# A change to a kernel

A Trainium2 kernel in raw Bass. Each change is traced through the code before it is run; then its result is given, and at the end why.

## The inputs

From the reference program:

~~~python
kernel_name = 'mk_adaln_d1_jaxref_r4_ba4b26'
_drawn_inputs = setup_inputs
def setup_inputs(seed: int=0):
    np.random.seed(seed)
    _w = jnp.asarray
    def _L0_attn_setup():
        import jax, jax.numpy as jnp
        import numpy as np
        NUM_HEADS = 16
        key = jax.random.key(seed)
        k1, k2, k3, k4 = jax.random.split(key, 4)
        B, N, D = (4, 512, 256)
        inputs = jax.random.normal(k1, (B, N, D), dtype=jnp.float32)
        w_in = jax.random.normal(k2, (3 * D, D), dtype=jnp.float32) * D ** (-0.5)
        w_out = jax.random.normal(k3, (D, D), dtype=jnp.float32) * D ** (-0.5)
        b_out = jax.random.normal(k4, (D,), dtype=jnp.float32) * 0.02
        return {'inputs': inputs, 'w_in': w_in, 'w_out': w_out, 'b_out': b_out}
    _L0_attn_in = _L0_attn_setup()
    def _L0_ffn_setup():
        import jax, jax.numpy as jnp
        import numpy as np
        DIM = 256
        def _reference_tuple_inner(x, W_r, W_k, W_v, mu_r, mu_k):
            B, T, C = x.shape
            x_prev = jnp.concatenate([jnp.zeros((B, 1, C), x.dtype), x[:, :-1, :]], axis=1)
            xr = mu_r * x + (1.0 - mu_r) * x_prev
            xk = mu_k * x + (1.0 - mu_k) * x_prev
            r = jax.nn.sigmoid(jnp.einsum('btc,dc->btd', xr, W_r))
            k = jnp.einsum('btc,dc->btd', xk, W_k)
            k_act = jnp.square(jax.nn.relu(k))
            out = r * jnp.einsum('btc,dc->btd', k_act, W_v)
            new_state = x[:, -1, :]
            return (out, new_state)
        key = jax.random.key(seed)
        ks = jax.random.split(key, 6)
        B, T, C = (8, 512, DIM)
        x = jax.random.normal(ks[0], (B, T, C), dtype=jnp.float32)
        s = 1.0 / np.sqrt(C)
        W_r = jax.random.uniform(ks[1], (C, C), jnp.float32, -s, s)
        W_k = jax.random.uniform(ks[2], (C, C), jnp.float32, -s, s)
        W_v = jax.random.uniform(ks[3], (C, C), jnp.float32, -s, s)
        mu_r = jax.random.uniform(ks[4], (C,), jnp.float32)
        mu_k = jax.random.uniform(ks[5], (C,), jnp.float32)
        return {'x': x, 'W_r': W_r, 'W_k': W_k, 'W_v': W_v, 'mu_r': mu_r, 'mu_k': mu_k}
    _L0_ffn_in = _L0_ffn_setup()
    _L0_c = _w((lambda *s: np.random.randn(*s).astype(np.float32) * 0.05)(8, 256))
    _L0_wmod = _w((lambda *s: np.random.randn(*s).astype(np.float32) * 0.05)(256, 6 * 256) * 256 ** (-0.5))
    _d = {'L0_attn_inputs': _L0_attn_in['inputs'], 'L0_attn_w_in': _L0_attn_in['w_in'], 'L0_attn_w_out': _L0_attn_in['w_out'], 'L0_attn_b_out': _L0_attn_in['b_out'], 'L0_ffn_W_r': _L0_ffn_in['W_r'], 'L0_ffn_W_k': _L0_ffn_in['W_k'], 'L0_ffn_W_v': _L0_ffn_in['W_v'], 'L0_ffn_mu_r': _L0_ffn_in['mu_r'], 'L0_ffn_mu_k': _L0_ffn_in['mu_k'], 'L0_c': _L0_c, 'L0_wmod': _L0_wmod}
    _x0 = _d['L0_attn_inputs']
    _d['L0_attn_inputs'] = jax.random.normal(jax.random.fold_in(jax.random.key(seed), 1), (8, 1024, 256), dtype=_x0.dtype)
    del _x0
    return _d
def setup_inputs(seed=0):
    import zlib
    import numpy as np
    out = dict(_drawn_inputs(seed))
    spreads = {}
    factors = {'L0_attn_b_out': 25.454,
     'L0_ffn_W_r': 8.0,
     'L0_ffn_W_k': 3.02,
     'L0_ffn_W_v': 2.769,
     'L0_ffn_mu_r': 8.0,
     'L0_ffn_mu_k': 5.006}
    for name, (base, spread) in spreads.items():
        noise = np.random.default_rng([zlib.crc32(name.encode()), seed]).standard_normal(out[name].shape)
        drawn = base * np.exp(spread * noise) if base else spread * noise
        out[name] = jnp.asarray(drawn.astype(out[name].dtype))
    for name, factor in factors.items():
        out[name] = (out[name] * factor).astype(out[name].dtype)
    return out
~~~

## The kernel

This version passes the check below. Parts that the changes do not touch are left out, as marked.

~~~python
from contextlib import ExitStack
import concourse.bass as bass
from concourse import mybir
F32 = mybir.dt.float32
F32R = mybir.dt.float32r
BF16 = mybir.dt.bfloat16
I32 = mybir.dt.int32
ALU = mybir.AluOpType
ACT = mybir.ActivationFunctionType
AX_X = mybir.AxisListType.X
P = 128
B, N, D, H = 8, 1024, 256, 16
HD = D // H
KC = D // P
NT = N // P
G = 4
HALF = 512
QT = 256
STEPS = 12
EPS = 1e-5
SCALE = float(HD) ** -0.5
MASKED = -3.0e38
Q_PARTS = (0, 0, 0, 1, 1, 2)
K_PARTS = (0, 1, 2, 0, 1, 0)
ROWS = len(Q_PARTS) * HD
MROWS = 3
# ... lines 27 to 32 stand in the diff
        spans = [(0, P * (i + 1))] if i < 4 else [(0, HALF), (HALF, P * (i + 1))]
        for second, (k0, k1) in enumerate(spans):
            width = k1 - k0
            heads = min(G, HALF // width)
            heads = 1 if heads == 3 else heads
            units += [(i, range(h, h + heads), k0, k1, second) for h in range(0, G, heads)]
# ... lines 39 to 49 stand in the diff
BACK_STEPS = dict(zip(BACK_UNITS, (2, 5, 9, 10, 13)))
BACK_END = 15
TAIL_LAG = 5
W_QK, W_V, W_O, W_R, W_K, W_F = 0, 1024, 1536, 2048, 2560, 3072
W_ALL = 3584
def build(nc, x, w_in_t, w_out_t, b_out, w_r_t, w_k_t, w_v_t, mu_r, mu_k, c_t, wmod, out):
    x_tiles = x.rearrange("b (t p) c -> b p t c", p=P)
    out_tiles = out.rearrange("b (t p) c -> b p t c", p=P)
    def wait(eng, sem, value):
        if not (isinstance(value, int) and value <= 0):
            eng.wait_ge(sem, value)
    with ExitStack() as ctx:
        def sb(name, shape, dt=F32):
            return ctx.enter_context(nc.sbuf_tensor(name, shape, dt))
        def ps(name, shape, dt=F32):
            return ctx.enter_context(nc.psum_tensor(name, shape, dt))
        def sem(name):
            return ctx.enter_context(nc.semaphore(name))
        passed = {name: sem(f"passed_{name}") for name in ("sp", "pool", "dve")}
        def wait_apart(eng, name, semaphore, value):
# ... lines 70 to 77 stand in the diff
        w_hi = sb("w_hi", [P, W_ALL], F32R)
        w_lo = sb("w_lo", [P, W_ALL], F32R)
# ... lines 80 to 85 left out
        mod_t = sb("mod_t", [P, B * 8])
# ... lines 87 to 90 left out
        q_stack = [sb(f"q_stack{i}", [ROWS + MROWS, G, N], BF16) for i in range(2)]
        k_stack = [sb(f"k_stack{i}", [ROWS + MROWS, G, N], BF16) for i in range(2)]
        q_parts = [sb(f"q_part{i}", [P, N], BF16) for i in range(3)]
        k_parts = [sb(f"k_part{i}", [P, N], BF16) for i in range(3)]
        qk_rest = sb("qk_rest", [P, HALF])
        v_ones = sb("v_ones", [P, NT, H, HD, 2])
        weights = sb("weights", [P, 2, G, HALF])
# ... lines 98 to 138 left out
        recip_rows = [nc.dram_tensor(f"recip_rows{i}", (H, HALF), F32, kind="Internal").ap() for i in range(2)]
# ... lines 140 to 147 left out
        mod_ready = sem("mod_ready")
        gates_done = sem("gates_done")
# ... lines 150 to 156 stand in the diff
        max_split = sem("max_split")
        max_placed = [sem(f"max_placed{i}") for i in range(2)]
        cols_ready = sem("cols_ready")
        exp_done = sem("exp_done")
# ... lines 161 to 181 left out
        parts_done = sem("parts_done")
# ... lines 183 to 209 left out
        wmod_sb = weights[:].rearrange("p a h n -> p (a h n)")[:, 0:KC * 6 * D].rearrange("p (k n) -> p k n", k=KC)
# ... lines 211 to 218 left out
        def attends(kind):
            return kind in ("start", "second", "mid", "last")
        def fronts(kind):
            return kind in ("first", "start", "second", "mid")
        def backs(kind):
            return kind in ("second", "mid", "last", "drain")
        def has_rows(kind, s):
            return fronts(kind) if s == G - 1 else attends(kind)
        def has_late(kind, s):
            return backs(kind) if s == 0 else attends(kind)
        def pipeline(eng, body):
# ... lines 230 to 235 left out
            body(B, "drain")
        def timeline(b, kind):
            if kind == "drain":
                for t in range((G - 1) * TAIL_LAG + BACK_END):
                    at = [(b - 1, G - 1, t + STEPS)] + [(b, s, t - TAIL_LAG * s) for s in range(G)]
                    yield 0, t, [(bb, s, u) for bb, s, u in at if 0 <= u < BACK_END]
                return
            for s in range(G):
                for t in range(STEPS):
                    at = []
                    if s > 0 and backs(kind):
                        at.append((b, s - 1, t + STEPS))
                    if s == 0 and kind in ("mid", "last"):
                        at.append((b - 1, G - 1, t + STEPS))
# ... lines 250 to 257 stand in the diff
            return b * (UNITS * G) + (UNITS * (s + 1) + u)
        def quarters(b, s):
            return b * G + (s - G)
        def front_unit(b, kind, s, t):
            if s == 0 and attends(kind):
# ... lines 263 to 275 left out
        def back_unit(bb, s, u):
            for name, step in BACK_STEPS.items():
                if u == step:
                    return name, quarters(bb, s) + 1
            return None
        def dense_units(b, kind):
            units = []
# ... lines 283 to 291 left out
        BEFORE = {"start": "first", "second": "start", "mid": "second", "last": "mid", "drain": "last"}
        def gaps(t):
            first, n = sum(PER_STEP[:t]), PER_STEP[t]
            out = [[] for _ in range(5)]
            for k in range(n):
                out[k * 5 // n].append(first + k)
            return out
# ... lines 299 to 302 left out
        def _(sp):
# ... lines 304 to 307 left out
            sp.dma_start(wmod_sb, wmod.rearrange("(k p) n -> p k n", p=P)).then_inc(small_loaded, 16)
            sp.dma_start(c_sb.rearrange("p (k b) -> p k b", k=KC),
                         c_t.rearrange("(k p) b -> p k b", p=P)).then_inc(small_loaded, 16)
            with nc.allow_non_contiguous_dma("two short columns"):
                sp.dma_start(mus[:, 0, :], mu_r.rearrange("(k p) -> p k", p=P)).then_inc(small_loaded, 16)
                sp.dma_start(mus[:, 1, :], mu_k.rearrange("(k p) -> p k", p=P)).then_inc(small_loaded, 16)
            sp.dma_start(b_rows, b_out.rearrange("(a n) -> a n", a=1).partition_broadcast(B)
                         .rearrange("q a n -> q (a n)")).then_inc(small_loaded, 16)
            sp.wait_ge(gates_done, 1)
            sp.dma_start(gate_rows, gate_out.rearrange("p a n -> p (a n)")).then_inc(gate_stored, 16)
            sp.wait_ge(gate_stored, 16)
# ... lines 319 to 333 stand in the diff
                sp.dma_start(att[64 * (s % 2):64 * (s % 2) + 64, s // 2, cols],
                             val_out[half][0:P:2, :]).then_inc(att_placed[half], 16)
                sp.dma_start(sums[half][32 * s:32 * s + 32, :],
                             val_out[half][1:P:32, :]).then_inc(att_placed[half], 16)
            def spread_recips(b, half):
                hold(recip_done, b * 2 + (half + 1))
                sp.dma_start(recip_rows[half].rearrange("h n -> (h n)").rearrange("(p n) -> p n", p=P),
                             sums[half][:]).then_inc(recip_stored[half], 16)
                hold(recip_stored[half], b * 16 + 16)
                hold(att_done, b * 2 + half)
                for c in range(KC):
                    rows = recip_rows[half][8 * c:8 * c + 1, :]
                    sp.dma_start(recips[:, c, :], bass.AP(tensor=rows.tensor, offset=rows.offset,
                                                          ap=[[HALF, 8], [0, HD], [1, HALF]])
                                 ).then_inc(recip_in[half], 16)
            def load_residual(b, s):
                if isinstance(b, int) and b == B:
                    hold(val_done, val_index(b, 0, 0) - 1)
                    sp.dma_start(xq_tail[s], x_tiles[b - 1, :, 2 * s:2 * s + 2, :]).then_inc(xq_tail_in[s], 16)
# ... lines 353 to 356 left out
            def load_gates(b):
                hold(x1_done, quarters(b, 0))
                sp.dma_start(gates_att[:].rearrange("p a n -> p (a n)"),
                             gate_rows[bass.ds(b - 1, 1), 0:2 * D].partition_broadcast(P)).then_inc(gates_att_in, 16)
            def load_mix_gate(b):
                hold(out_done, quarters(b, 0))
                sp.dma_start(gates_mix[:], gate_rows[bass.ds(b - 1, 1), 2 * D:3 * D].partition_broadcast(P)
                             ).then_inc(gates_mix_in, 16)
# ... lines 365 to 371 stand in the diff
                        for quarter in range(G) if kind == "drain" else [s]:
                            load_residual(b, quarter)
                    if has_late(kind, s):
                        if s == 1:
                            hold(att_done, b * 2)
                        if s == 0:
# ... lines 378 to 383 stand in the diff
                    if attends(kind):
                        hold(max_done, unit_index(b, s - 1, MT1) + 1)
# ... lines 386 to 391 stand in the diff
                    if attends(kind):
                        if s == 0:
                            hold(att_done, b * 2 - 1)
                        place_values(b, s, 0)
                    if has_rows(kind, s):
                        hold(max_done, unit_index(b, s, MT0) + 1)
# ... lines 398 to 403 stand in the diff
            for i in range(2):
                sp.wait_ge(out_stored[i], 16 * 2 * (B - 1))
            sp.wait_ge(out_stored_tail, 16 * G)
        @block.gpsimd
        def _(pool):
# ... lines 409 to 422 left out
            def rstd(var, mv, out_t, mv_done, var_done, rstd_done, count):
                wait_apart(pool, "pool", mv_done, count)
                nc.gpsimd.tensor_scalar(var[:], mv[:, :, 1], EPS, None, ALU.add).then_inc(var_done, 1)
# ... lines 426 to 432 stand in the diff
            def front(b, kind, s, t):
# ... lines 434 to 441 stand in the diff
                    nc.gpsimd.tensor_tensor(side[2][:, cols], qk_rest[:], side[1][:, cols],
                                            ALU.subtract).then_inc(parts_done, 1)
                if unit and unit[0] == "transposed":
                    _, k, count = unit
                    cols = slice(QT * k, QT * (k + 1))
                    pool.wait_ge(free["transposed"], count)
                    nc.gpsimd.tensor_tensor(h_lo[:, :, cols], h_full[:], h_hi[:, :, cols].bitcast(F32),
                                            ALU.subtract).then_inc(h_lo_done, 1)
                if s == 1 and fronts(kind) and t + 2 in T_STEPS:
                    k = T_STEPS.index(t + 2)
                    rstd(var_a, mv_a, rstd_a, mv_a_done, var_a_done, rstd_a_done, b * 4 + (4 + k + 1))
            def back(b, s, u):
# ... lines 454 to 470 left out
                if u == 6:
                    now, before = h2[s % 2], h2[1 - s % 2]
# ... lines 473 to 475 left out
                    else:
                        nc.gpsimd.tensor_copy(now[:, :, 0:1], before[:, :, QT:QT + 1]).then_inc(prev_col_done, 1)
# ... lines 478 to 481 left out
                if u == 8:
                    wait(pool, ready["key"], q)
# ... lines 484 to 502 left out
            def body(b, kind):
                for s, t, at in timeline(b, kind):
# ... lines 505 to 507 left out
                    for item in at:
                        back(*item)
            pipeline(nc.gpsimd, body)
        @block.scalar
        def _(act):
            act.wait_ge(w_loaded, 96)
            nc.scalar.activation(w_hi[:], w_raw, ACT.Copy).then_inc(w_hi_done, 1)
# ... lines 515 to 527 stand in the diff
                nc.scalar.activation(val_out[half][:], val_ps[:], ACT.Copy).then_inc(val_copied, 1)
            def front(b, kind, s, t):
                unit = front_unit(b, kind, s, t)
                if not unit:
                    return
                name, k, count = unit
                act.wait_ge(ready[name], count)
                if name == "v":
                    if k == 0:
                        wait(act, val_done, val_index(b, 0, 0))
                    nc.scalar.activation(v_ones[:, 2 * k:2 * k + 2, :, :, 0],
                                         dense_ps[:].rearrange("p a (h d) -> p a h d", h=H), ACT.Copy
                                         ).then_inc(free["v"], 1)
# ... lines 541 to 549 stand in the diff
                        act.wait_ge(mod_a_done, b + 2)
                    wait(act, h_lo_done, count - 1)
                    for c in range(KC):
                        nc.scalar.activation(h_full[:, c, :], dense_ps[:, c, :], ACT.Identity,
                                             bias=mod_front[:, c:c + 1], scale=mod_front[:, 2 + c:3 + c])
                    for c in range(KC):
                        last = nc.scalar.activation(h_hi[:, c, QT * k:QT * (k + 1)], dense_ps[:, c, :],
                                                    ACT.Identity, bias=mod_front[:, c:c + 1],
                                                    scale=mod_front[:, 2 + c:3 + c])
                    last.then_inc(free["transposed"], 1)
            def back(b, s, u):
                q = quarters(b, s)
                if u == 1:
                    act.wait_ge(att_done, b * 2 - (1 if s < 2 else 0))
                    wait(act, ready["out"], q)
                    nc.scalar.activation(o_hi[:], att_n[:, :, QT * s:QT * (s + 1)], ACT.Copy).then_inc(o_hi_done, 1)
                if u == 6:
                    act.wait_ge(ready["norm"], q + 1)
                    if s == 0:
                        act.wait_ge(mod_c_done, b)
                    for c in range(KC):
                        last = nc.scalar.activation(h2[s % 2][:, c, 1:1 + QT], dense_ps[:, c, :], ACT.Identity,
                                                    bias=mod_back[:, c:c + 1], scale=mod_back[:, 2 + c:3 + c])
                    last.then_inc(free["norm"], 1)
                if u == 8:
                    wait(act, ready["key"], q)
                    for m in range(2):
                        act.wait_ge(mixed_done, q * 2 + (m + 1))
                        nc.scalar.activation(mix_hi[:, m], mixed[:, m], ACT.Copy).then_inc(mix_hi_done, 1)
                if u == 10:
                    act.wait_ge(ready["recept"], q + 1)
                    wait(act, free["value"], q)
                    nc.scalar.activation(recept[:], dense_ps[:], ACT.Tanh, scale=0.5).then_inc(free["recept"], 1)
                if u == 11:
                    act.wait_ge(ready["key"], q + 1)
                    nc.scalar.activation(k_relu[:], dense_ps[:], ACT.Relu).then_inc(free["key"], 1)
                    act.wait_ge(free["key"], q + 1)
                    wait(act, ready["value"], q)
                    nc.scalar.activation(k_sq[:], k_relu[:], ACT.Square)
# ... lines 589 to 600 stand in the diff
                        copy_values(b, s, 0)
                    front(b, kind, s, t)
            pipeline(nc.scalar, body)
        @block.vector
        def _(dve):
            for i in range(2):
                nc.vector.memset(k_stack[i][ROWS:ROWS + MROWS, :, :], 1.0)
# ... lines 608 to 610 left out
            nc.vector.scalar_tensor_tensor(c_silu, c_tanh, 1.0, c_sb, ALU.add, ALU.mult).then_inc(setup_chain, 1)
            dve.wait_ge(setup_chain, 1)
# ... lines 613 to 619 stand in the diff
                last = nc.vector.tensor_scalar(mods[:, :, i:i + 2], mods[:, :, i:i + 2], 1.0, None, ALU.add)
            last.then_inc(setup_done, 1)
            gate_in = dense_flat[0:B, :]
# ... lines 623 to 639 left out
            dve.wait_ge(gate_stored, 16)
            nc.vector.memset(zero_col[:], 0.0).then_inc(setup_done, 1)
# ... lines 642 to 648 stand in the diff
                    wait(dve, max_placed[half], (b * G + (s + 1)) * 48)
                    nc.vector.tensor_copy(max_rows[half][:], bank[:].bitcast(BF16)[0:3 * G, 0:HALF]
                                          ).then_inc(max_done, 1)
# ... lines 652 to 654 left out
                nc.vector.reduce_max(dest, bank[:, 0:len(heads) * (k1 - k0)].rearrange(
                    "p (h k) -> p h k", h=len(heads)), AX_X).then_inc(max_done, 1)
                if u == FIRST_HALF - 1:
# ... lines 658 to 660 left out
            def split_max(b, s, half, upto):
                chain = b * (7 * G) + (7 * (s + 1) + 3 * half)
                dve.wait_ge(max_done, upto)
                src = max_a[:, 4 * half:4 * half + 4]
                parts = max_parts[half]
# ... lines 666 to 669 left out
                nc.vector.tensor_scalar(parts[:, :, 0:G], src, -1.0, None, ALU.mult).then_inc(max_chain, 1)
# ... lines 671 to 674 left out
                nc.vector.tensor_copy(parts[:, :, G:2 * G], max_rest[:]).then_inc(max_chain, 1)
# ... lines 676 to 692 left out
            def front(b, kind, s, t):
# ... lines 694 to 697 left out
                if t + 1 in T_STEPS:
                    k = T_STEPS.index(t + 1)
                    wait(dve, ready["transposed"], b * 4 + (4 + k))
# ... lines 701 to 707 left out
                                    b * 4 + (4 + k + 1))
            def rest_of_qk(b, kind, s, t):
# ... lines 710 to 720 stand in the diff
                nc.vector.reciprocal(sums[half][:], sums[half][:]).then_inc(recip_done, 1)
            def back(b, s, u):
                q = quarters(b, s)
                xr = residual(b, s)
                if u == 0 and s < 2:
                    dve.wait_ge(recip_in[s], b * 32)
                    wait(dve, o_lo_done, quarters(b, 0) - (2 if s == 0 else 0))
                    cols = slice(HALF * s, HALF * (s + 1))
                    nc.vector.tensor_tensor(att_n[:, :, cols], att[:, :, cols], recips[:], ALU.mult
                                            ).then_inc(att_done, 1)
                if u == 0 and s == 0:
                    nc.vector.tensor_copy(mod_back[:], mod_t[:, bass.ds(b * 8 - 4, 4)]).then_inc(mod_c_done, 1)
                if u == 3:
                    dve.wait_ge(ready["out"], q + 1)
                    ga = gates_att[:, 0:1, :].broadcast_to([P, 2, D])
                    nc.vector.tensor_tensor(gated[:], dense_ps[:], ga, ALU.mult).then_inc(free["out"], 1)
                    dve.wait_ge(free["out"], q + 1)
                    dve.wait_ge(xb_done, q + 1)
                    nc.vector.tensor_tensor(xr, xr, gated[:], ALU.add).then_inc(x1_done, 1)
                if u == 4:
                    dve.wait_ge(x1_done, q + 1)
                    layernorm_stats(xr, stats_c, mv_c, stats_c_done, mv_c_done, q + 1)
                if u == 5:
                    wait(dve, ready["norm"], q)
                    layernorm_apply(xr, mv_c, rstd_c, xn_c, rstd_c_done, xn_c_done, q + 1)
                if u == 7:
                    dve.wait_ge(diff_done, q + 1)
                    wait(dve, mix_lo_done, q * 2)
                    for m in range(2):
                        for c in range(KC):
                            last = nc.vector.scalar_tensor_tensor(
                                mixed[:, m, c, :], h2_diff[:, c, :], mus[:, m, c:c + 1],
                                h2[s % 2][:, c, 0:QT], ALU.mult, ALU.add)
                        last.then_inc(mixed_done, 1)
                if u == 14:
                    dve.wait_ge(ready["value"], q + 1)
                    wait(dve, out_done, q)
                    nc.vector.scalar_tensor_tensor(mix_out[:], recept[:], 1.0, dense_ps[:], ALU.add, ALU.mult
                                                   ).then_inc(free["value"], 1)
# ... lines 760 to 766 stand in the diff
                    for item in at:
                        back(*item)
                    front(b, kind, s, t)
                    for u in units[1] + units[2] + units[3]:
                        maximum(b, s, u)
                    rest_of_qk(b, kind, s, t)
                    for u in units[4]:
                        maximum(b, s, u)
                    if t == 8 and s == G - 1 and attends(kind):
# ... lines 776 to 780 left out
        def _(pe):
            pe.wait_ge(silu_done, 1)
# ... lines 783 to 789 stand in the diff
                    last = nc.tensor.matmul(dense_ps[0:B, i, :], silu[:, c, :], wmod_sb[:, c, col:col + D],
                                            start=(c == 0), stop=(c == KC - 1))
# ... lines 792 to 813 stand in the diff
                    for i in range(4):
                        last = nc.tensor.transpose(bank[:].bitcast(BF16)[0:3 * G, P * i:P * (i + 1)],
                                                   max_parts[half][:, i, :], ident_bf[:])
                    last.then_inc(rows_ready, 1)
                    return
                i, heads, k0, k1, _ = ORDER[u]
                width = k1 - k0
                stack = (s + 1) % 2
                diagonal = k1 == P * (i + 1)
                for n, h in enumerate(heads):
                    end = n == len(heads) - 1
                    last = nc.tensor.matmul(bank[:, n * width:(n + 1) * width],
                                            q_stack[stack][0:ROWS, h, P * i:P * (i + 1)],
                                            k_stack[stack][0:ROWS, h, k0:k1],
                                            start=(n == 0), stop=(end and not diagonal), skip_group_check=True)
                    if diagonal:
                        last = nc.tensor.matmul(bank[:, (n + 1) * width - P:(n + 1) * width], ident_bf[:],
                                                causal[:], start=False, stop=end, skip_group_check=True)
                last.then_inc(rows_ready, 1)
            def values(b, s, t):
                q0, q1, j = COL_STEPS[t]
                base = 0 if t < 4 else HALF
# ... lines 836 to 842 stand in the diff
                    pe.wait_ge(free["v"], b * 4 + {0: 1, 2: 2, 8: 4}[t])
                for h in range(G):
                    last = nc.tensor.matmul(val_ps[32 * h:32 * h + 32, q0 - base:q1 - base],
                                            v_ones[:, j, G * s + h].rearrange("p d a -> p (d a)"),
                                            weights[:, t % 2, h, 0:q1 - q0],
                                            start=(j == 0), stop=(q0 == P * j and q1 == q0 + P),
                                            skip_group_check=True)
                last.then_inc(val_done, 1)
# ... lines 851 to 855 left out
                return last
# ... lines 857 to 863 stand in the diff
                               lambda c: h_hi[:, c, cols], lambda c: h_lo[:, c, cols])
# ... lines 865 to 870 left out
            def tokens_times(a_hi, a_lo, at):
                for i in range(2):
                    cols = slice(P * i, P * (i + 1))
# ... lines 874 to 876 left out
            def front(unit):
                name, k, count = unit
                if name == "v":
                    for i in range(2):
                        cols = slice(P * (2 * k + i), P * (2 * k + i + 1))
# ... lines 882 to 891 left out
            def back(b, s, u):
                unit = back_unit(b, s, u)
                if not unit:
                    return
                name, count = unit
                if name == "out":
                    pe.wait_ge(o_lo_done, count)
                    last = tokens_times(o_hi[:], o_lo[:], W_O)
                if name == "norm":
                    pe.wait_ge(xn_c_done, count)
                    last = transposes(xn_c)
                if name == "recept":
                    pe.wait_ge(mix_lo_done, count * 2 - 1)
                    last = tokens_times(mix_hi[:, 0], mix_lo[:, 0], W_R)
                if name == "key":
                    pe.wait_ge(mix_lo_done, count * 2)
                    for m in range(KC):
                        last = product(dense_ps[:, m, :], w(w_hi, W_K, D, P * m, P * (m + 1)),
                                       w(w_lo, W_K, D, P * m, P * (m + 1)),
                                       lambda c: mix_hi[:, 1, c, :], lambda c: mix_lo[:, 1, c, :])
                if name == "value":
                    pe.wait_ge(k_lo_done, count)
                    last = tokens_times(k_hi[:], k_lo[:], W_F)
                last.then_inc(ready[name], 1)
            def body(b, kind):
                dense = dense_units(b, kind)
                before = [None] if kind == "first" else [dense_units(b - 1, BEFORE[kind])[-1]]
                def claim_dense():
                    if before[0]:
# ... lines 921 to 955 stand in the diff
    import concourse.bacc as bacc
    from concourse.bass_utils import run_bass_kernel_spmd
    w_in = np.asarray(inputs["L0_attn_w_in"])
    by_head = w_in[:2 * D].reshape(2, H // G, G, HD, D).transpose(0, 1, 3, 2, 4).reshape(2 * D, D)
# ... lines 960 to 978 left out
~~~

## The check

Each version is built for the chip and then run in the instruction-level simulator with its race detector on. The run must end, and the outputs must be finite and agree with the reference within bounds. A version can fail by a data race, a semaphore race, a deadlock, NaN or inf, wrong values, a read of memory that it has not written, or a refusal by the build. The simulator fills memory that was never written with NaN and refuses most reads of bytes that still belong to an earlier tile. The race detector takes semaphore waits and drains, with what follows from them, as order. Queue order serves between TensorE's matmuls and transposes, except in the row-tile case below; on another engine it does not order a compute instruction's write after an earlier compute instruction's read, whatever the distance. It also counts as data races, when nothing orders them, two engines on one PSUM bank and 32-partition quadrant, reads included; two matmuls from different row tiles of one tiling mode into one bank and quadrant; and two Pool instructions in which different Q7 cores both read or both write the same 16 partitions, the cores being counted from each operand's start partition. A wait on an engine's compute instruction covers its earlier compute instructions. Most reads of SBUF or PSUM bytes last written under another tensor's name are refused, padding included.

## Change 1, to the kernel above

~~~diff
--- before.py
+++ after.py
@@ -27,6 +27,10 @@
 FILL = 2 * len(Q_PARTS) * 16
 COL_STEPS = [(P * j, HALF, j) for j in range(4)] + [(max(HALF, P * j), N, j) for j in range(NT)]
 DIAGONAL = [t for t, (q0, _, j) in enumerate(COL_STEPS) if q0 == P * j]
+COL_HEADS = [{1: 4, 2: 2, 3: 1, 4: 1}[(q1 - q0) // P] for q0, q1, _ in COL_STEPS]
+COL_FIRST = [sum(G // n for n in COL_HEADS[:t]) for t in range(STEPS + 1)]
+COLS = COL_FIRST[STEPS]
+MT0_AFTER = 3
 def row_units():
     units = []
     for i in range(NT):
@@ -39,11 +43,11 @@
     return units
 ROW_UNITS = row_units()
 FIRST_HALF = sum(1 for u in ROW_UNITS if u[0] < 4)
-MT0 = FIRST_HALF + 3
+MT0 = FIRST_HALF + MT0_AFTER
 ORDER = ROW_UNITS[:MT0] + ["mt0"] + ROW_UNITS[MT0:]
 MT1 = len(ORDER)
 UNITS = MT1 + 1
-PER_STEP = [0, 0, 3, 2, 5, 5, 5, 5, 5, 4, 3, 2]
+PER_STEP = [3, 3, 3, 3, 4, 4, 4, 4, 4, 3, 3, 1]
 assert sum(PER_STEP) == len(ORDER)
 V_STEPS, QK_STEPS, T_STEPS = (0, 1, 2, 3), (4, 6, 7, 8), (4, 6, 8, 11)
 BACK_UNITS = ("out", "norm", "recept", "key", "value")
@@ -70,8 +74,8 @@
             if not (isinstance(value, int) and value <= 0):
                 eng.wait_ge(semaphore, value)
                 eng.sem_inc(passed[name], 1)
-        col_ps = [ps(f"col_ps{i}", [P, 2, HALF]) for i in range(2)]
-        row_ps = [ps(f"row_ps{i}", [P, HALF]) for i in range(2)]
+        col_ps = [ps(f"col_ps{i}", [P, HALF]) for i in range(3)]
+        row_ps = [ps(f"row_ps{i}", [P, HALF]) for i in range(3)]
         val_ps = ps("val_ps", [P, HALF])
         dense_ps = ps("dense_ps", [P, 2, QT])
         dense_flat = dense_ps[:].rearrange("p a n -> p (a n)")
@@ -150,7 +154,7 @@
         gate_stored = sem("gate_stored")
         setup_done = sem("setup_done")
         ones_done = sem("ones_done")
-        stack_filled = [sem(f"stack_filled{i}") for i in range(2)]
+        stack_filled = [[sem(f"stack_filled{i}_half{h}") for h in range(2)] for i in range(2)]
         rows_ready = sem("rows_ready")
         max_done = sem("max_done")
         max_chain = sem("max_chain")
@@ -250,8 +254,13 @@
                     if backs(kind):
                         at.append((b, s, t))
                     yield s, t, [(bb, ss, u) for bb, ss, u in at if u < BACK_END]
-        def exp_index(b, s, t, pair):
-            return b * (24 * G) + (24 * s + 2 * t + pair)
+        def exp_index(b, s, c):
+            return b * (COLS * G) + (COLS * s + c)
+        def bank_of(position, period):
+            if position >= 3:
+                return position % 3, 3
+            last = max(p for p in range(period) if p % 3 == position)
+            return position, position + period - last
         def val_index(b, s, t):
             return b * (STEPS * G) + (STEPS * s + t)
         def unit_index(b, s, u):
@@ -319,15 +328,17 @@
             sp.wait_ge(setup_done, 3)
             def hold(semaphore, value):
                 wait_apart(sp, "sp", semaphore, value)
-            def fill_stacks(b, s):
-                buf = (s + 1) % 2
-                hold(cols_ready, exp_index(b, s, 0, 0))
-                hold(parts_done, b * 8 + (12 if s == 3 else 4 if s == 0 else 8))
-                lo = 64 * ((s + 1) % 2)
-                for side, parts, which in ((q_stack, q_parts, Q_PARTS), (k_stack, k_parts, K_PARTS)):
+            def fill_stacks(b, s, half, sides):
+                buf = s % 2
+                hold(cols_ready, exp_index(b, s - 2, COLS if half else COL_FIRST[8]))
+                hold(parts_done, b * 8 + (8 * (s // 4) + 4 * (s % 4 // 2) + 2 * (half + 1)))
+                lo = 64 * (s % 2)
+                cols = slice(HALF * half, HALF * (half + 1))
+                for side in sides:
+                    stack, parts, which = ((q_stack, q_parts, Q_PARTS), (k_stack, k_parts, K_PARTS))[side]
                     for r, part in enumerate(which):
-                        sp.dma_start(side[buf][HD * r:HD * (r + 1), :, :],
-                                     parts[part][lo:lo + 64, :]).then_inc(stack_filled[buf], 16)
+                        sp.dma_start(stack[buf][HD * r:HD * (r + 1), :, cols],
+                                     parts[part][lo:lo + 64, cols]).then_inc(stack_filled[buf][half], 16)
             def place_values(b, s, half):
                 hold(val_copied, b * (2 * G) + (2 * s + half + 1))
                 cols = slice(HALF * half, HALF * (half + 1))
@@ -365,7 +376,7 @@
             def body(b, kind):
                 for s in range(1 if kind == "drain" else G):
                     if has_rows(kind, s):
-                        fill_stacks(b, s)
+                        fill_stacks(b, s + 1, 1, (0,))
                     if backs(kind) and s == 0:
                         load_gates(b)
                     if backs(kind):
@@ -378,6 +389,8 @@
                             place_values(b - 1, G - 1, 1)
                         else:
                             place_values(b, s - 1, 1)
+                    if has_rows(kind, s) and not attends(kind):
+                        fill_stacks(b, s + 1, 1, (1,))
                     if fronts(kind) and s == (1 if kind == "first" else 0):
                         hold(xn_a_done, b * 4 + 4)
                         sp.dma_start(xa[:], x_tiles[bass.ds(b + 1, 1)]).then_inc(xa_in, 16)
@@ -386,6 +399,8 @@
                         for part in range(3):
                             sp.dma_start(q_stack[s % 2][ROWS + part:ROWS + part + 1, :, HALF:N],
                                          max_rows[1][G * part:G * part + G, :]).then_inc(max_placed[1], 16)
+                        if has_rows(kind, s):
+                            fill_stacks(b, s + 1, 1, (1,))
                     if backs(kind) and s == 0:
                         load_mix_gate(b)
                         spread_recips(b - 1, 1)
@@ -398,6 +413,8 @@
                         for part in range(3):
                             sp.dma_start(q_stack[(s + 1) % 2][ROWS + part:ROWS + part + 1, :, 0:HALF],
                                          max_rows[0][G * part:G * part + G, :]).then_inc(max_placed[0], 16)
+                    if fronts(kind) if s >= 2 else attends(kind):
+                        fill_stacks(b, s + 2, 0, (0, 1))
                     if attends(kind) and s == G - 1:
                         spread_recips(b, 0)
             pipeline(nc.sync, body)
@@ -426,7 +443,7 @@
                 pool.wait_ge(var_done, count)
                 nc.gpsimd.tensor_tensor(out_t[:], var[:], neg_half[:], ALU.pow).then_inc(rstd_done, 1)
             def select(b, s, t):
-                wait_apart(pool, "pool", exp_done, exp_index(b, s, t, 1) + 1)
+                wait_apart(pool, "pool", exp_done, exp_index(b, s, COL_FIRST[t + 1]))
                 w = weights[:, t % 2, :, 0:P]
                 nc.gpsimd.affine_select(out=w, in_=w, compare_op=ALU.is_ge, fill=0.0, base=0,
                                         pattern=[[0, G], [1, P]], channel_multiplier=-1).then_inc(sel_done, 1)
@@ -434,8 +451,8 @@
                 unit = front_unit(b, kind, s, t)
                 if unit and unit[0] == "qk":
                     _, k, count = unit
-                    side = q_parts if k % 4 < 2 else k_parts
-                    cols = slice(HALF * (k % 2), HALF * (k % 2 + 1))
+                    side = (q_parts, k_parts)[k % 2]
+                    cols = slice(HALF * (k % 4 // 2), HALF * (k % 4 // 2 + 1))
                     wait_apart(pool, "pool", free["qk"], count)
                     nc.gpsimd.tensor_copy(side[1][:, cols], qk_rest[:]).then_inc(part2_done, 1)
                     pool.wait_ge(part2_done, count)
@@ -515,13 +532,17 @@
             act.wait_ge(small_loaded, 80)
             nc.scalar.activation(c_tanh, c_sb, ACT.Tanh, scale=0.5).then_inc(tanh_done, 1)
             act.wait_ge(setup_done, 3)
-            def exps(b, s, t, pair):
+            def exps(b, s, t, c):
                 q0, q1, _ = COL_STEPS[t]
-                act.wait_ge(cols_ready, exp_index(b, s, t, pair) + 1)
-                if pair == 0:
+                n = COL_HEADS[t]
+                h = (c - COL_FIRST[t]) * n
+                act.wait_ge(cols_ready, exp_index(b, s, c) + 1)
+                if h == 0:
                     wait(act, val_done, val_index(b, s, t) - 1)
-                nc.scalar.activation(weights[:, t % 2, 2 * pair:2 * pair + 2, 0:q1 - q0],
-                                     col_ps[pair][:, :, 0:q1 - q0], ACT.Exp, scale=SCALE).then_inc(exp_done, 1)
+                bank, _ = bank_of(COLS * s + c, COLS * G)
+                nc.scalar.activation(weights[:, t % 2, h:h + n, 0:q1 - q0],
+                                     col_ps[bank][:, 0:n * (q1 - q0)].rearrange("p (h q) -> p h q", h=n),
+                                     ACT.Exp, scale=SCALE).then_inc(exp_done, 1)
             def copy_values(b, s, half):
                 act.wait_ge(val_done, val_index(b, s, 12 if half else 4))
                 wait(act, att_placed[half], (b * G + s) * 32)
@@ -541,9 +562,10 @@
                 if name == "qk":
                     if k % 4 == 0:
                         for i in range(2):
-                            wait(act, stack_filled[i], (b * 2 + (1 if s == 0 else 2)) * FILL)
-                    side = q_parts if k % 4 < 2 else k_parts
-                    nc.scalar.activation(side[0][:, HALF * (k % 2):HALF * (k % 2 + 1)], dense_flat, ACT.Copy
+                            for half in range(2):
+                                wait(act, stack_filled[i][half], (b * 2 + (1 if s == 0 else 2)) * FILL)
+                    side, half = (q_parts, k_parts)[k % 2], k % 4 // 2
+                    nc.scalar.activation(side[0][:, HALF * half:HALF * (half + 1)], dense_flat, ACT.Copy
                                          ).then_inc(part1_done, 1)
                 if name == "transposed":
                     if k == 0:
@@ -589,12 +611,13 @@
                     nc.scalar.activation(k_hi[:], k_relu[:], ACT.Square).then_inc(k_hi_done, 1)
             def body(b, kind):
                 for s, t, at in timeline(b, kind):
-                    if attends(kind):
-                        exps(b, s, t, 0)
+                    units = range(COL_FIRST[t], COL_FIRST[t + 1]) if attends(kind) else ()
+                    for c in units[:len(units) // 2]:
+                        exps(b, s, t, c)
                     for item in at:
                         back(*item)
-                    if attends(kind):
-                        exps(b, s, t, 1)
+                    for c in units[len(units) // 2:]:
+                        exps(b, s, t, c)
                     if t == 0 and has_late(kind, s):
                         copy_values(*((b - 1, G - 1) if s == 0 else (b, s - 1)), 1)
                     if t == 4 and attends(kind):
@@ -613,7 +636,7 @@
             nc.vector.tensor_scalar(c_silu, c_silu, 0.5, None, ALU.mult).then_inc(silu_done, 1)
             dve.wait_ge(mod_ready, 1)
             mods = mod_t[:].rearrange("p (b i) -> p b i", i=8)
-            nc.vector.tensor_copy(mods, col_ps[0][:, 0, 0:8 * B].rearrange("p (i b) -> p b i", b=B)
+            nc.vector.tensor_copy(mods, col_ps[0][:, 0:8 * B].rearrange("p (i b) -> p b i", b=B)
                                   ).then_inc(setup_chain, 1)
             dve.wait_ge(setup_chain, 2)
             for i in (2, 6):
@@ -642,7 +665,7 @@
             dve.wait_ge(setup_done, 3)
             def maximum(b, s, u):
                 at = unit_index(b, s, u)
-                bank = row_ps[u % 2]
+                bank = row_ps[bank_of(UNITS * ((s + 1) % G) + u, UNITS * G)[0]]
                 dve.wait_ge(rows_ready, at + 1)
                 if u == MT1 or ORDER[u] == "mt0":
                     half = int(u == MT1)
@@ -710,11 +733,11 @@
                 unit = front_unit(b, kind, s, t)
                 if unit and unit[0] == "qk":
                     _, k, count = unit
-                    side = q_parts if k % 4 < 2 else k_parts
+                    side, half = (q_parts, k_parts)[k % 2], k % 4 // 2
                     dve.wait_ge(part1_done, count)
                     wait(dve, parts_done, count - 1)
                     nc.vector.tensor_tensor(qk_rest[:], dense_flat,
-                                            side[0][:, HALF * (k % 2):HALF * (k % 2 + 1)],
+                                            side[0][:, HALF * half:HALF * (half + 1)],
                                             ALU.subtract).then_inc(free["qk"], 1)
             def reciprocals(b, half):
                 dve.wait_ge(att_placed[half], b * (32 * G) + 32 * G)
@@ -760,7 +783,7 @@
             def body(b, kind):
                 for s, t, at in timeline(b, kind):
                     units = gaps(t) if has_rows(kind, s) else [[]] * 5
-                    if t == 1 and attends(kind):
+                    if t == 0 and attends(kind):
                         maximum(b, s - 1, MT1)
                     for u in units[0]:
                         maximum(b, s, u)
@@ -783,7 +806,7 @@
             silu = c_silu.rearrange("p (k b) -> p k b", k=KC)
             for i, col in enumerate((0, P, D, D + P, 3 * D, 3 * D + P, 4 * D, 4 * D + P)):
                 for c in range(KC):
-                    nc.tensor.matmul(col_ps[0][:, 0, B * i:B * (i + 1)], wmod_sb[:, c, col:col + P], silu[:, c, :],
+                    nc.tensor.matmul(col_ps[0][:, B * i:B * (i + 1)], wmod_sb[:, c, col:col + P], silu[:, c, :],
                                      start=(c == 0), stop=(c == KC - 1))
             for i, col in enumerate((2 * D, 5 * D)):
                 for c in range(KC):
@@ -792,22 +815,27 @@
             last.then_inc(mod_ready, 1)
             pe.wait_ge(consts_done, 1)
             pe.wait_ge(setup_done, 3)
-            def score_columns(b, s, t, pair):
+            def score_columns(b, s, t, c):
                 q0, q1, j = COL_STEPS[t]
-                if pair == 0 and t in (0, 4):
+                n = COL_HEADS[t]
+                if c in (0, COL_FIRST[4]):
                     pe.wait_ge(max_placed[t // 4], b * (48 * G) + 48 * (s + 1))
-                wait(pe, exp_done, exp_index(b, s, t, pair) - 1)
-                for h in range(2):
-                    last = nc.tensor.matmul(col_ps[pair][:, h, 0:q1 - q0],
-                                            k_stack[s % 2][:, 2 * pair + h, P * j:P * (j + 1)],
-                                            q_stack[s % 2][:, 2 * pair + h, q0:q1], start=True, stop=True)
+                bank, ago = bank_of(COLS * s + c, COLS * G)
+                wait(pe, exp_done, exp_index(b, s, c) + (1 - ago))
+                for i in range(n):
+                    h = (c - COL_FIRST[t]) * n + i
+                    last = nc.tensor.matmul(col_ps[bank][:, i * (q1 - q0):(i + 1) * (q1 - q0)],
+                                            k_stack[s % 2][:, h, P * j:P * (j + 1)],
+                                            q_stack[s % 2][:, h, q0:q1], start=(i == 0), stop=(i == n - 1),
+                                            skip_group_check=True)
                 last.then_inc(cols_ready, 1)
             def row_unit(b, s, u):
                 at = unit_index(b, s, u)
-                bank = row_ps[u % 2]
-                if u == 0:
-                    pe.wait_ge(stack_filled[(s + 1) % 2], (b * 2 + ((s + 1) // 2 + 1)) * FILL)
-                wait(pe, max_done, at - 1)
+                number, ago = bank_of(UNITS * ((s + 1) % G) + u, UNITS * G)
+                bank = row_ps[number]
+                if u in (0, FIRST_HALF):
+                    pe.wait_ge(stack_filled[(s + 1) % 2][int(u > 0)], (b * 2 + ((s + 1) // 2 + 1)) * FILL)
+                wait(pe, max_done, at + (1 - ago))
                 if u == MT1 or ORDER[u] == "mt0":
                     half = int(u == MT1)
                     pe.wait_ge(max_split, b * (2 * G) + (2 * (s + 1) + half + 1))
@@ -836,7 +864,7 @@
                 if t in DIAGONAL:
                     pe.wait_ge(sel_done, b * (8 * G) + (8 * s + DIAGONAL.index(t) + 1))
                 else:
-                    pe.wait_ge(exp_done, exp_index(b, s, t, 1) + 1)
+                    pe.wait_ge(exp_done, exp_index(b, s, COL_FIRST[t + 1]))
                 if t in (0, 4):
                     wait(pe, val_copied, b * (2 * G) + (2 * s + t // 4))
                 if s == 0 and t in (0, 2, 8):
@@ -857,7 +885,7 @@
             def w(part, at, n, lo=0, hi=None):
                 return lambda c: part[:, at + c * n + lo:at + c * n + (n if hi is None else hi)]
             def qk_unit(chunk, k):
-                side, half = k // 2, k % 2
+                side, half = k % 2, k // 2
                 at = D * side + P * chunk
                 cols = slice(HALF * half, HALF * (half + 1))
                 return product(dense_flat, w(w_hi, W_QK, 512, at, at + P), w(w_lo, W_QK, 512, at, at + P),
@@ -921,35 +949,38 @@
                         pe.wait_ge(free[before[0][2]], before[0][3])
                     before[0] = dense.pop(0)
                 for s, t, at in timeline(b, kind):
-                    units = gaps(t) if has_rows(kind, s) else [[]] * 5
-                    if attends(kind):
-                        score_columns(b, s, t, 0)
-                        if t == 1:
-                            row_unit(b, s - 1, MT1)
-                    for u in units[0]:
-                        row_unit(b, s, u)
-                    if attends(kind):
-                        score_columns(b, s, t, 1)
-                    for u in units[1]:
-                        row_unit(b, s, u)
-                    if t > 0 and attends(kind):
-                        values(b, s, t - 1)
-                    if t == 0 and has_late(kind, s):
-                        values(b - 1, G - 1, STEPS - 1) if s == 0 else values(b, s - 1, STEPS - 1)
-                    for u in units[2]:
-                        row_unit(b, s, u)
+                    cols = attends(kind)
+                    late = (b, s, t - 1) if t else (b - 1, G - 1, STEPS - 1) if s == 0 else (b, s - 1, STEPS - 1)
+                    has_values = cols if t else has_late(kind, s)
                     unit = front_unit(b, kind, s, t)
+                    backs_now = [item for item in at if back_unit(*item)]
+                    work = (4 * cols + 4 * has_values + 6 * bool(unit) + 6 * len(backs_now)) or 1
+                    rows = iter(range(sum(PER_STEP[:t]), sum(PER_STEP[:t + 1])) if has_rows(kind, s) else ())
+                    total, state = (PER_STEP[t] if has_rows(kind, s) else 0), [0, 0]
+                    def rows_after(amount):
+                        state[0] += amount
+                        while state[1] < min(total, (total * state[0] + work // 2) // work):
+                            row_unit(b, s, next(rows))
+                            state[1] += 1
+                    for c in range(COL_FIRST[t], COL_FIRST[t + 1]) if cols else ():
+                        score_columns(b, s, t, c)
+                        if t:
+                            rows_after(COL_HEADS[t])
+                    if t == 0 and cols:
+                        row_unit(b, s - 1, MT1)
+                        rows_after(4)
+                    if has_values:
+                        values(*late)
+                        rows_after(4)
                     if unit:
                         claim_dense()
                         front(unit)
-                    for u in units[3]:
-                        row_unit(b, s, u)
-                    for item in at:
-                        if back_unit(*item):
-                            claim_dense()
-                            back(*item)
-                    for u in units[4]:
-                        row_unit(b, s, u)
+                        rows_after(6)
+                    for item in backs_now:
+                        claim_dense()
+                        back(*item)
+                        rows_after(6)
+                    rows_after(work)
             pipeline(nc.tensor, body)
 def kernel(**inputs):
     import numpy as np
~~~

### Trace

**Step 1, the hunks.**
1. Adds COL_HEADS, COL_FIRST, COLS and MT0_AFTER = 3.
2. Changes PER_STEP.
3. `col_ps` and `row_ps` become three single-bank tensors each.
4. `stack_filled` is split per half.
5. `exp_index` counts column units; `bank_of` is new.
6. `fill_stacks` now works on a half and a choice of sides, in four SP places.
7. `select`, `exps`, `score_columns` and `row_unit` use the new counts and banks.
8. The QK order becomes q0, k0, q1, k1 on PE, ACT, DVE and Pool.
9. ACT waits for four fill semaphores.
10. DVE takes MT1 at t == 0.
11. The PE body interleaves rows by weight.

**Step 2, constants.** Step widths in blocks are 4,3,2,1,4,4,4,4,4,3,2,1. Heads are 1,1,2,4,1,1,1,1,1,1,2,4. COL_FIRST is 0,4,8,10,11,15,19,23,27,31,35,37,38, so COLS = 38. Row units number 11 + 27 = 38; ORDER has 39 entries, FIRST_HALF = 11, MT0 = 14, MT1 = 39, UNITS = 40. PER_STEP gives 12 + 20 + 7 = 39, so the assert holds. PSUM: 3 + 3 + 1 + 1 = 8 banks.

**Step 3, is a bank reused too early?** The column period is 152. Positions 0, 1, 2 follow 150, 151, 149, so `ago` is 2, 2, 5. PE waits for `exp_index + (1 - ago)`, which is exactly the count after the last occupant. At b = 0, c = 3 it waits for 1; c = 0..2 give values ≤ 0 and are skipped. The row period is 160: positions 0, 1, 2 follow 159, 157, 158, `ago` 1, 4, 4. `(s + 1) % G` maps s = 3 and s = -1 to 0, in step with `unit_index`. MT1 (position 39 of its group) is issued before the next u = 0 on both PE and DVE.

**Step 4, one bank, several heads.** Four heads of 128 columns fill 512 fp32. Only i == 0 has `start`; the Trainium skill's PSUM page says it clears the bank's bits, and later matmuls overwrite their own clear columns. ACT reads the same layout through the rearrange into `weights[:, t % 2, h:h + n, ...]`. `range` and `()` both slice. Step 3 has one unit, with h == 0, so the `val_done` wait is kept.

**Step 5, does a fill overwrite live stack data?** The half-0 fill for stage s+2 holds `cols_ready` at 38s + 27, so t = 0..7 are complete. Steps 8..11 read k blocks 4..7 and q from 512 on, which is half 1. The rows of that stage were issued earlier on PE. The half-1 fill for s+1 holds at 38s, when all of stage s-1 is complete. The max rows sit on partitions 96..98, and their placements follow a hold of the same kind in the SP queue.

**Step 6, are the parts ready and kept?** For s+2 = 2 the hold is 4 + 2 = 6: with the new order k = 4, 5 are q and k of half 0. For s+2 = 4 it is 10; at b = -1 that is 2. Half 1 of stage s+1 holds 4, 8, 8, 12. Overwriting: at s == 0 ACT waits for (2b+1)·192 on all four semaphores, covering stages 0 and 1. At the other QK stage it waits for (2b+2)·192. Each half receives 12 DMAs × 16 = 192. The next generation of either half cannot start before these waits, since it needs newer `parts_done` or later columns.

**Step 7, row reads.** u = 0 waits for half 0; u = 11 (i = 4, step 3) waits for half 1. Rows with i < 4 touch only columns below 512. For s = 3 the count is 2b + 3, the first fill of the next batch. The first pass (b = -1, s = 3) needs count 1, supplied for half 0 by SP's stage-2 end and for half 1 in SP's stage 3.

**Step 8, the SP cycle.** PE at step 3 needs the k side of half 1. SP issues it after `max_done` for MT1, which PE issues at t = 0, and before `load_mix_gate` and `spread_recips`. At s = 1 SP first holds `att_done` b·2. DVE reaches that after row u = 0, whose half-0 fill was issued at the end of stage 0. `recip_in[1]` also comes from stage 0. No cycle.

**Step 9, do the PE and DVE row orders disagree?** With n = 4, DVE runs all four maxima before `rest_of_qk`. If a step held both a QK unit and a back unit, PE would have issued (4·14 + 10)//20 = 3 rows before waiting for `free["qk"]`, and DVE would wait for the fourth: a deadlock. Does such a step exist? QK steps are 4, 6, 7, 8. Back units fall on t = 2, 5, 9, 10, and 13 - 12 = 1. They are disjoint. T steps 4, 6, 8, 11 are disjoint too. V steps 1 and 2 coincide, but `free["v"]` comes from ACT, whose waits there do not need rows of the same step.

**Step 10, step 5 "norm".** PE waits for `xn_c_done`, which DVE produces after units[0]. PE has issued (32 + 7)//14 = 2 rows by then; one is enough. A fourth row of a step needs only the maximum of its first row, also in units[0]. Four columns in three banks: the fourth needs only the first exp, in ACT's first half before the back items.

**Step 11, DVE rereads.** MT1's `rows_ready` follows PE's `max_split` wait, so the split's reads of `max_a` are ordered before the next u = 0 write. Lines 652 to 654 and 658 to 660 are left out.

**Step 12, operands.** The fill DMA writes [16, 4, 512] strided from [64, 512]. The max-row DMA already writes a strided [1, 4, 512] from [4, 512], and element order is unchanged. The setup read moves to `col_ps[0][:, 0:64]`, the same columns that PE writes.

**Step 13, weighing.** No fault was found. The riskiest access is the early half-0 fill under running columns, closed by `hold(cols_ready, ... COL_FIRST[8])`. The riskiest ordering is the weighted rows, closed by the disjoint QK and back steps. What remains is in the unseen lines. A pass is forecast.

Verdict before the run: it passes the check (chance of passing: 85 in 100).

### Result

The version passed the check.

## Why change 1 passed

A near version read memory that it had not written, or went out of bounds:

~~~text
RuntimeError: Attempt to read data for sbuf tensor max_rows1 (id: 38) accessed memory that's uninitialized
~~~

From that version to this one:

~~~diff
--- before.py
+++ after.py
@@ -48,5 +48,5 @@
 MT1 = len(ORDER)
 UNITS = MT1 + 1
-PER_STEP = [4, 3, 2, 2, 4, 4, 4, 4, 4, 3, 3, 2]
+PER_STEP = [3, 3, 3, 3, 4, 4, 4, 4, 4, 3, 3, 1]
 assert sum(PER_STEP) == len(ORDER)
 V_STEPS, QK_STEPS, T_STEPS = (0, 1, 2, 3), (4, 6, 7, 8), (4, 6, 8, 11)
@@ -258,7 +258,6 @@
             return b * (COLS * G) + (COLS * s + c)
         def bank_of(position, period):
-            before = [p for p in range(position)][-3:]
             if position >= 3:
-                return position % 3, len(before)
+                return position % 3, 3
             last = max(p for p in range(period) if p % 3 == position)
             return position, position + period - last
@@ -785,5 +784,5 @@
                 for s, t, at in timeline(b, kind):
                     units = gaps(t) if has_rows(kind, s) else [[]] * 5
-                    if t == 1 and attends(kind):
+                    if t == 0 and attends(kind):
                         maximum(b, s - 1, MT1)
                     for u in units[0]:
@@ -964,9 +963,11 @@
                             row_unit(b, s, next(rows))
                             state[1] += 1
-                    if t == 1 and cols:
-                        row_unit(b, s - 1, MT1)
                     for c in range(COL_FIRST[t], COL_FIRST[t + 1]) if cols else ():
                         score_columns(b, s, t, c)
-                        rows_after(COL_HEADS[t])
+                        if t:
+                            rows_after(COL_HEADS[t])
+                    if t == 0 and cols:
+                        row_unit(b, s - 1, MT1)
+                        rows_after(4)
                     if has_values:
                         values(*late)
~~~

The count of `max_done` is the easiest place to break. SP waits with `hold(max_done, unit_index(b, s - 1, MT1) + 1)` and then reads `max_rows[1]`. That count proves the MT1 write only if DVE performs the units in `unit_index` order.

PER_STEP now puts rows in step 0, so MT1 must move ahead of them. DVE does so with `if t == 0 and attends(kind)` before `units[0]`. PE issues `row_unit(b, s - 1, MT1)` before any `rows_after`, since the column loop has `if t:`.

The near version kept MT1 at `t == 1` with four rows in step 0. At b = 0, s = 0, the 39 ORDER units of the first pass leave `max_done` at 39. SP needs 40. The maximum of row u = 0 supplies that, while MT1 (index 39) has not written `max_rows1`. SP's placement DMA is the likely reader in the message, which names only the tensor.

The changed test in `bank_of` is inert: `len(before)` is 3 whenever `position >= 3`. The deciding rule comes from the code (a counting semaphore shows how many increments, not which) and from the simulator's refusal of unwritten bytes. This version's clean run on a chip is not run.

The trace in hindsight. Step 3 decided it: MT1 "is issued before the next u = 0 on both PE and DVE", which is what the near version lacked. The trace used it for bank reuse and did not tie it to SP's `max_done` hold of 40 against 39 earlier units; step 13 named other risks instead. The recounts agree: 38 column units, 39 ORDER entries, and `ago` of 2, 2, 5 and 1, 4, 4. The pass settles for the simulator the doubts about lines 652 to 660 in step 11 and the unprinted `front_unit` lines behind steps 9 and 10.

To carry over. When work is moved ahead of a unit whose completion is proved by a position in a shared counting semaphore, check that the engine still performs the units in the order of the index formula, and find the first wait that an early increment could satisfy.
